# A change to a kernel

A Trainium2 kernel in raw Bass. Each change is traced through the code before it is run; then its result is given, and at the end why.

## The inputs

The reference program's inputs, by name, type and shape:

~~~text
x: float32 [8, 512, 512]
ctx_2048: float32 [8, 64, 512]
mask_BxS2_bk0: bool [8, 64]
L0_ffn_w1: float32 [2048, 512]
L0_ffn_g1: float32 [512]
L0_ffn_w2: float32 [2048, 512]
L0_ffn_g2: float32 [512]
L0_ffn_w3: float32 [512, 2048]
L0_ffn_g3: float32 [2048]
~~~

## The kernel

This version passes the check below. Parts that the changes do not touch are left out, as marked.

~~~python
import math
from contextlib import ExitStack
import concourse.bass as bass
from concourse import mybir
ALU = mybir.AluOpType
ACT = mybir.ActivationFunctionType
AX_X = mybir.AxisListType.X
F32 = mybir.dt.float32
BF16 = mybir.dt.bfloat16
U8 = mybir.dt.uint8
F16 = mybir.dt.float16
I16 = mybir.dt.int16
I8 = mybir.dt.int8
P = 128
NEG = 1e30
LN_EPS = 1e-5
RMS_EPS = 1e-8
ACT_MAX_FLOOR = 1e-4
QMAX = 127.0
LN3 = math.log(3.0)
AF_TOP = ACT_MAX_FLOOR / QMAX
HF_ONE = QMAX
HF_TOP = ACT_MAX_FLOOR / HF_ONE
W_LEAST = 1e-15
def bit_ffn_xattn(nc, x, xT, ctx_rows, mask, maskT, w1T, w2T, w3T, g1, g2, g3, out):
    B, S, D = x.shape
    M = ctx_rows.shape[1]
    H = g3.shape[0]
    KD = D // P
    KH = H // P
    TPB = S // P
    NT = B * TPB
    NCH = 4
    CH = H // NCH
    HB = 8
    HALF = HB * P
    NHALF = H // HALF
    WC = 4
    WN = D * H // P // WC
    SPLIT = B // 2
    assert CH == 512 and KD * 2 == HB and TPB == 4 and 2 * M == P and D == 512
    with ExitStack() as ctx:
        def sb(name, shape, dt=F32):
            return ctx.enter_context(nc.sbuf_tensor(name, shape, dt))
        def ps(name, shape, dt=F32):
            return ctx.enter_context(nc.psum_tensor(name, shape, dt))
        def sem(name):
            return ctx.enter_context(nc.semaphore(name))
        X = sb("X", [P, NT * D])
# ... lines 50 to 92 left out
        ident16 = sb("ident16", [P, P], F16)
# ... lines 94 to 114 left out
        NZ = 4
# ... lines 116 to 126 left out
        q3T = stageB[:, 3 * H:3 * H + H // 2].bitcast(F16).rearrange("p (k q) -> p k q", q=P)
        c3_bytes = stageB[:, 3 * H + H // 2:3 * H + 3 * H // 4].bitcast(I8)
        c3 = c3_bytes.rearrange("p (k q s) -> p k s q", q=P, s=2)
        c3_pairs = c3_bytes.bitcast(F16)
        q3L = gh0[:, 0:H // 2].bitcast(F16).rearrange("p (k q) -> p k q", q=P)
# ... lines 132 to 140 left out
        hsc = sb("hsc", [P, 1])
        S1 = [ps(f"S1_{i}", [P, CH]) for i in range(2)]
        S2 = [ps(f"S2_{i}", [P, CH]) for i in range(2)]
        DN = ps("DN", [P, D])
        R = [ps(f"R{i}", [P, D]) for i in range(2)]
        CT = R[0][:, 0:KD * M]
        TB = ps("TB", [P, D])[:, 0:D // 2].bitcast(F16)
        TB8 = TB.bitcast(I8)
        xP = S1 + S2
        q3P = [bank[:, 0:D // 2].bitcast(F16) for bank in (S1[0], S1[1], S2[0])]
        q3P8 = [bank.bitcast(I8) for bank in q3P]
        s_const_ones = sem("const_ones")
        s_const_mhalf = sem("const_mhalf")
# ... lines 154 to 231 left out
        s_q12_made = sem("q12_made")
# ... lines 233 to 245 left out
        s_h_f = sem("h_f")
        s_h_sc = sem("h_sc")
        s_c3_made = sem("c3_made")
        s_c3_dve = sem("c3_dve")
        s_gh_last = sem("gh_last")
        s_turn3_ps = sem("turn3_ps")
        s_q3_made = sem("q3_made")
        s_q3_ps = sem("q3_ps")
        s_q3_dve = sem("q3_dve")
        s_q3_act = sem("q3_act")
        s_down_top = sem("down_top")
        s_down_ps = sem("down_ps")
        s_x2_made = sem("x2_made")
        s_stored = sem("stored")
        w_in = [[sem(f"w{i + 1}_in_{k}") for k in range(WC)] for i in range(3)]
        def xtile(t):
            return X[:, bass.ds(t * D, D)]
        W1f = W1q[:, :, :, :].rearrange("p c k n -> p (c k n)")
        W2f = W2q[:, :, :, :].rearrange("p c k n -> p (c k n)")
        W3f = W3q[:, :, :].rearrange("p k n -> p (k n)")
        def pairs(rows):
            return rows.rearrange("p (k s) q -> p k s q", s=2)
        def split(cols):
            return cols.rearrange("p (k q s) -> p k s q", q=P, s=2)
        def blocks(cols):
            return cols.rearrange("p (k s q) -> p k s q", q=P, s=2)
        block = ctx.enter_context(nc.Block())
        def batches(eng, slot):
            def four(b, **kw):
                for j in range(TPB):
                    slot(b, j, **kw)
            for j in range(2, TPB):
                slot(0, j, attn=True, prep=True)
            with eng.Fori(1, B - 2) as b:
                four(b, attn=True, prep=True)
            four(B - 2, attn=True)
            for j in range(TPB - 1):
                slot(B - 1, j, last=True)
        def later(t, n=1):
            return not (isinstance(t, int) and t < n)
        @block.sync
        def _(sp):
            def load_ctxc(a):
                if later(a):
                    sp.wait_ge(s_cc_made, a)
                    sp.nop(nofuse=True)
                sp.dma_start(ctxc[:, :], ctx_rows[a]).then_inc(s_ctxc_in, 16)
            def load_ctxr(a):
                if later(a):
                    sp.wait_ge(s_ro_ps, 2 * a)
                    sp.nop(nofuse=True)
                for h in range(2):
                    sp.dma_start(ctxr[h * M:(h + 1) * M, :], ctx_rows[a]).then_inc(s_ctxr_in, 16)
            def load_xT(a):
                if later(a):
                    sp.wait_ge(s_half_ps, a)
                    sp.nop(nofuse=True)
                sp.dma_start(xTs[:, :, :, :].rearrange("p k j q -> p (k j q)"), xT[a]).then_inc(s_xT_in, 16)
            def load_x(a):
                if later(a):
                    sp.wait_ge(s_x_in, a * 16)
                    sp.nop(nofuse=True)
                dst = X[:, bass.ds(a * (TPB * D), TPB * D)]
                sp.dma_start(dst, x[a].rearrange("(p j) d -> p (j d)", p=P)).then_inc(s_x_in, 16)
            def load_w(dst, w, k, landed):
                sp.dma_start(dst[:, k * WN:(k + 1) * WN], w[:, k * WN:(k + 1) * WN]).then_inc(landed, 16)
            def store(b, j, t):
                sp.wait_ge(s_x2_made, t + 1)
                sp.nop(nofuse=True)
                dst = out[b].rearrange("(p j) d -> p j d", p=P)[:, j, :]
                sp.dma_start(dst, xtile(t)).then_inc(s_stored, 16)
            sp.dma_start(mask8T[:, :], maskT).then_inc(s_mask_in, 16)
            sp.dma_start(mask8[:, :], mask.partition_broadcast(P)).then_inc(s_mask_in, 16)
# ... lines 319 to 347 left out
            sp.wait_ge(s_w3_pool, 1)
            def slot(b, j, last=False, attn=False, prep=False):
                t = b * TPB + j
                if j < 2:
                    store(b - 1, j + TPB - 2, t - 2)
                else:
                    store(b, j - 2, t - 2)
                if prep and j == 0:
                    load_ctxc(b + 2)
                    load_x(b + 2)
                if prep and j == 1:
                    load_xT(b + 2)
                if prep and j == 3:
                    load_ctxr(b + 2)
# ... lines 362 to 366 left out
        def _(pool):
# ... lines 368 to 374 left out
            def attention_mean(a):
                pool.wait_ge(s_x_sum, TPB * (a - 1))
                if later(a, 3):
                    pool.wait_ge(s_x_ss, TPB * (a - 2))
                pool.nop(nofuse=True)
                nc.gpsimd.tensor_scalar(xnm[:, :], xsum[:, :], -1.0 / D, 0.0, ALU.mult, ALU.add).then_inc(s_x_nm, 1)
# ... lines 381 to 396 left out
            def stage_a_mean(t, j):
                pool.wait_ge(s_x1_made, t + 1)
                if later(t):
                    pool.wait_ge(s_a_ga, 2 * t)
                    pool.wait_ge(s_a_vs, t)
                pool.nop(nofuse=True)
                nc.gpsimd.tensor_scalar(anm[:, :], x1sum[:, j:j + 1], -1.0 / D, 0.0, ALU.mult, ALU.add).then_inc(s_a_nm, 1)
            def stage_a_root(t, z):
                pool.wait_ge(s_a_vs, t + 1)
                pool.nop(nofuse=True)
                nc.gpsimd.tensor_scalar(avk[:, :], avs[:, :], (1.0 + RMS_EPS) / D * AF_TOP ** 2, RMS_EPS * LN_EPS * AF_TOP ** 2,
                                        ALU.mult, ALU.add).then_inc(s_a_vk, 1)
                pool.wait_ge(s_a_vk, t + 1)
                if later(t, NZ):
                    pool.wait_ge(s_a_f, 2 * (t - NZ + 1))
                nc.gpsimd.tensor_tensor(ak[z][:, :], avk[:, :], mhalf[:, 0:1], ALU.pow).then_inc(s_a_k, 1)
            def stage_a_peak(t, z):
                pool.wait_ge(s_a_am, t + 1)
                pool.wait_ge(s_a_k, t + 1)
                pool.nop(nofuse=True)
                nc.gpsimd.tensor_scalar(aa[z][:, :], am[z][:, :], ak[z][:, :], QMAX, ALU.mult, ALU.max).then_inc(s_a_max, 1)
                pool.wait_ge(s_a_max, t + 1)
            def stage_a_worth(t, z):
                stage_a_peak(t, z)
                if later(t, NZ):
                    pool.wait_ge(s_silu_made, NCH * (t - NZ + 1))
                nc.gpsimd.tensor_tensor(asc[z][:, :], aa[z][:, :], wc[:, 0:2], ALU.mult).then_inc(s_a_sc, 1)
                pool.wait_ge(s_a_sc, t + 1)
                nc.gpsimd.tensor_tensor(asq[z][:, :], asc[z][:, 1:2], mtwo[:, :], ALU.pow).then_inc(s_a_sq, 1)
            def stage_a_worth_gate(t):
                stage_a_peak(t, t)
                pool.nop(nofuse=True)
                nc.gpsimd.tensor_scalar(asc[t][:, 0:1], aa[t][:, 0:1], wc[:, 0:1], 1.0, ALU.mult, ALU.mult)\
                    .then_inc(s_a_sc, 1)
            def stage_a_worth_value(t):
                nc.gpsimd.tensor_scalar(asc[t][:, 1:2], aa[t][:, 1:2], wc[:, 1:2], 1.0, ALU.mult, ALU.mult)\
                    .then_inc(s_a_scv, 1)
                pool.wait_ge(s_a_scv, t + 1)
                nc.gpsimd.tensor_tensor(asq[t][:, :], asc[t][:, 1:2], mtwo[:, :], ALU.pow).then_inc(s_a_sq, 1)
            def quantize_12(t):
                pool.wait_ge(s_a_f, 2 * (t + 1))
                if later(t):
                    pool.wait_ge(s_turn12_ps, t)
                pool.nop(nofuse=True)
                for i in range(2):
                    nc.gpsimd.tensor_scalar(c12[:, :, i], ga[:, i, :], af[:, i:i + 1], 1.0,
                                            ALU.mult, ALU.mult).then_inc(s_c12_made, 1)
            def gain_3(t, n, q):
                pool.wait_ge(s_hp_made, NCH * t + n + 1)
                if later(t, 2):
                    pool.wait_ge(s_c3_made, NHALF * (t - 2) + n * NHALF // NCH + 1)
                elif n == 0:
                    pool.wait_ge(s_w2_act, t + 1)
                part = slice(n * CH, (n + 1) * CH)
                nc.gpsimd.tensor_tensor(gh[q][:, part], hp[:, part], g3b[:, part], ALU.mult).then_inc(s_gh_made, 1)
            def stage_h_root(t, z):
                pool.wait_ge(s_sq_made, NHALF * (t + 1))
                nc.gpsimd.tensor_tensor(hs1[:, :], hss[:, 0:1], hss[:, 1:2], ALU.add).then_inc(s_h_sum, 1)
                pool.wait_ge(s_h_sum, t + 1)
                pool.nop(nofuse=True)
                pool.wait_ge(s_a_sq, t + 1)
                pool.nop(nofuse=True)
                nc.gpsimd.tensor_scalar(hve[:, :], hs1[:, :], HF_TOP ** 2 / H, asq[z][:, :], ALU.mult, ALU.add).then_inc(s_h_ve, 1)
                pool.wait_ge(s_h_ve, t + 1)
                if later(t):
                    pool.wait_ge(s_h_a, t)
                nc.gpsimd.tensor_tensor(hk[:, :], hve[:, :], mhalf[:, 0:1], ALU.pow).then_inc(s_h_k, 1)
            steps = [0]
            def step(ins):
                steps[0] += 1
                ins.then_inc(s_coef_step, 1)
                pool.wait_ge(s_coef_step, steps[0])
# ... lines 469 to 480 left out
            def arctanh_choice(i, n):
                cols = slice(i, i + 1)
                r = ser[:, cols]
                pool.wait_ge(s_coef_ln, n)
                step(nc.gpsimd.tensor_tensor(lns[:, 0, cols], lns[:, 0, cols], lns[:, 1, cols], ALU.subtract))
                if i == 1:
                    step(nc.gpsimd.tensor_scalar(r, lns[:, 0, cols], high[:, cols], r, ALU.mult, ALU.add))
                    nc.gpsimd.tensor_scalar(wc[:, cols], r, W_LEAST, 0.0, ALU.max, ALU.add).then_inc(s_coef_ready, 1)
                else:
                    nc.gpsimd.tensor_scalar(wc[:, cols], lns[:, 0, cols], high[:, cols], r, ALU.mult, ALU.add).then_inc(s_coef_ready, 1)
                pool.wait_ge(s_coef_ready, i + 1)
            def weight_scale(i, src, dst, k, done):
                pool.wait_ge(s_w_inv, i + 1)
                pool.nop(nofuse=True)
                part = slice(k * WN, (k + 1) * WN)
                nc.gpsimd.tensor_scalar(dst[:, part].bitcast(I16), src[:, part], winv[:, i:i + 1], 1.0, ALU.mult, ALU.mult)\
                    .then_inc(done, 1)
# ... lines 498 to 532 left out
            gain_3(1, 2, 1)
            def slot(b, j, last=False, attn=False, prep=False):
                t = b * TPB + j
                ahead = not (last and j >= TPB - 2)
                gain_3(t - 1, 3, (j - 1) % 2)
                stage_h_root(t - 1, (j - 1) % NZ)
                if ahead:
                    stage_a_mean(t + 2, (j + 2) % TPB)
                quantize_12(t + 1)
                stage_a_worth(t + 1, (j + 1) % NZ)
                gain_3(t, 0, j % 2)
                if ahead:
                    stage_a_root(t + 2, (j + 2) % NZ)
                gain_3(t, 1, j % 2)
                if attn and j == 0:
                    attention(b + 1)
                gain_3(t, 2, j % 2)
                if prep and j == 2:
                    attention_mean(b + 2)
# ... lines 552 to 558 left out
        def _(act):
            def x_turned(k):
                act.wait_ge(s_turn_x, k + 1)
                nc.scalar.copy(xTs[:, k, :, :].rearrange("p j q -> p (j q)"), xP[k][:, :]).then_inc(s_xT_turned, 1)
            def attention_ccT(a):
                act.wait_ge(s_ccT_ps, a + 1)
                if later(a):
                    act.wait_ge(s_half_ps, a)
                nc.scalar.copy(ccT[:, :, :].rearrange("p k m -> p (k m)"), CT).then_inc(s_ccT_made, 1)
            def attention_half(a):
                act.wait_ge(s_half_ps, a + 1)
                if later(a):
                    act.wait_ge(s_scores_ps, a)
                nc.scalar.copy(half[:, :], R[1][:, 0:TPB // 2 * P]).then_inc(s_half_made, 1)
            def attention_exp(a):
                act.wait_ge(s_rs_made, a + 1)
                act.wait_ge(s_sd_made, a + 1)
                if later(a):
                    act.wait_ge(s_probT_ps, a)
                for j in range(TPB):
                    nc.scalar.activation(prob[:, j, :], sd[:, j, :], ACT.Exp, scale=rs[:, j:j + 1],
                                         accum_out=psum_p[:, j:j + 1]).then_inc(s_prob_made, 1)
            def attention_probT(a):
                act.wait_ge(s_probT_ps, a + 1)
                nc.scalar.copy(probT[:, :, :].rearrange("p i q -> p (i q)"), R[0][:, 0:TPB // 2 * P])\
                    .then_inc(s_probT_made, 1)
            def x_sum(a, j):
                if j == 0:
                    act.wait_ge(s_x_in, 16 * (a + 1))
                    if later(a, 3):
                        act.wait_ge(s_x_ve, a)
                    act.nop(nofuse=True)
                nc.scalar.activation(junk_x[:, j, :], xtile(a * TPB + j), ACT.Copy, accum_out=xsum[:, j:j + 1])\
                    .then_inc(s_x_sum, 1)
            def x_square(a, j):
                if j == 0:
                    act.wait_ge(s_x_nm, a - 1)
                    act.nop(nofuse=True)
                nc.scalar.activation(junk_x[:, j, :], xtile(a * TPB + j), ACT.Square, bias=xnm[:, j:j + 1],
                                     accum_out=xss[:, j:j + 1]).then_inc(s_x_ss, 1)
            def two(what, a, i):
                for e in range(i, i + 2):
                    what(a, e)
            def stage_a_var(t):
                act.wait_ge(s_a_nm, t + 1)
                if later(t):
                    act.wait_ge(s_a_vk, t)
                nc.scalar.activation(junk_a[:, :], xtile(t), ACT.Square, bias=anm[:, :], accum_out=avs[:, :])\
                    .then_inc(s_a_vs, 1)
            def quantize_3(t, h, q):
                if later(t):
                    act.wait_ge(s_turn3_ps, NHALF * (t - 1) + h + 1)
                elif h == 0:
                    act.wait_ge(s_w2_pool, 1)
                act.wait_ge(s_h_f, t + 1)
                nc.scalar.activation(c3[:, h * HB // 2:(h + 1) * HB // 2, :, :], blocks(gh[q][:, h * HALF:(h + 1) * HALF]),
                                     ACT.Copy, scale=hf[:, :]).then_inc(s_c3_made, 1)
            def turned_12(t, q):
                act.wait_ge(s_turn12_ps, t + 1)
                if later(t, 2):
                    act.wait_ge(s_up2_ps, NCH * (t - 1))
                nc.scalar.copy(q12T[q][:, :, :].rearrange("p (i k) q -> p i k q", i=2),
                               TB8.rearrange("p (k q i) -> p i k q", q=P, i=2)).then_inc(s_q12_made, 1)
            def silu(t, n, z):
                if n == 0:
                    act.wait_ge(s_a_sc, t + 1)
                if later(t) or n >= 2:
                    act.wait_ge(s_hp_made, NCH * t + n - 1)
                act.wait_ge(s_up1_ps, NCH * t + n + 1)
                nc.scalar.activation(sg[n % 2][:, :], S1[n % 2][:, :], ACT.Silu, scale=asc[z][:, 0:1])\
                    .then_inc(s_silu_made, 1)
            def square(t, h):
                act.wait_ge(s_hp_made, NCH * t + (h + 1) * NCH // NHALF)
                if later(t):
                    act.wait_ge(s_h_sum, t)
                nc.scalar.activation(junk[:, h * HALF:(h + 1) * HALF], hp[:, h * HALF:(h + 1) * HALF], ACT.Square,
                                     accum_out=hss[:, h:h + 1]).then_inc(s_sq_made, 1)
            def weight_abs(i, src, k, done, cut=WN):
                act.wait_ge(w_in[i][k], 16)
                unused = (W1f, W2f, W3f)[i]
                part = slice(k * WN, k * WN + cut)
                nc.scalar.activation(unused[:, part], src[:, part], ACT.Abs, accum_out=wabs[:, i, k:k + 1]).then_inc(done, 1)
            def weight_scale(i, src, dst, k, done):
                act.wait_ge(s_w_inv, i + 1)
                part = slice(k * WN, (k + 1) * WN)
                nc.scalar.activation(dst[:, part].bitcast(I16), src[:, part], ACT.Copy, scale=winv[:, i:i + 1]).then_inc(done, 1)
            def logs(c0, c1, n):
                act.wait_ge(s_coef_arg, c1)
                nc.scalar.activation(lns[:, :, c0:c1], arg[:, :, c0:c1], ACT.Ln).then_inc(s_coef_ln, 1)
            def table(c, func):
                nc.scalar.activation(warm[:, c:c + 1], ones[:, 0:1], func)
# ... lines 650 to 694 left out
            weight_scale(2, stageA, W3f, 3, s_w3_act)
            attention_probT(1)
            quantize_3(0, 0, 0)
            logs(2, 3, 2)
            square(1, 0)
            quantize_3(0, 1, 0)
            table(3, ACT.Silu)
            def slot(b, j, last=False, attn=False, prep=False):
                t = b * TPB + j
                silu(t, 0, j % NZ)
                square(t - 1, 1)
                if attn and j == 1:
                    attention_exp(b + 1)
                if prep and j >= 2:
                    two(x_sum if j == 2 else x_square, b + 2, 0)
                if not (last and j >= TPB - 2):
                    stage_a_var(t + 2)
                silu(t, 1, j % NZ)
                if attn and j == 0:
                    attention_ccT(b + 1)
                if attn and j == 1:
                    attention_probT(b + 1)
                if prep and j == 2:
                    two(x_sum, b + 2, 2)
                if attn and j == 0:
                    attention_half(b + 1)
                    two(x_square, b + 1, 2)
                busy = attn and j in (0, 2)
                if not busy:
                    silu(t, 2, j % NZ)
                    turned_12(t + 1, (j + 1) % 2)
                for h in range(NHALF):
                    quantize_3(t - 1, h, (j - 1) % 2)
                if busy:
                    silu(t, 2, j % NZ)
                    turned_12(t + 1, (j + 1) % 2)
                silu(t, 3, j % NZ)
                square(t, 0)
            batches(act, slot)
            t = NT - 1
            silu(t, 0, t % NZ)
            square(t - 1, 1)
            silu(t, 1, t % NZ)
            quantize_3(t - 1, 0, (t - 1) % 2)
            silu(t, 2, t % NZ)
            square(t, 0)
            silu(t, 3, t % NZ)
            square(t, 1)
            act.wait_ge(s_turn3_ps, NHALF * t)
            act.wait_ge(s_h_f, t + 1)
            nc.scalar.activation(c3[:, HB // 2:, :, :], blocks(gh[t % 2][:, HALF:]), ACT.Copy, scale=hf[:, :]).then_inc(s_c3_made, 1)
            act.wait_ge(s_q3_ps, 2)
            nc.scalar.copy(pairs(q3T[:, HB:3 * HB // 2, :]), split(q3P8[1][:, 0:CH])).then_inc(s_q3_act, 1)
        @block.vector
        def _(dve):
            def attention_cc(a):
                dve.wait_ge(s_ctxc_in, 16 * (a + 1))
                nc.vector.bn_stats(cstat[:, :], ctxc[:, :]).then_inc(s_cc_stat, 1)
                dve.wait_ge(s_cc_stat, a + 1)
                dve.nop(nofuse=True)
                nc.vector.bn_aggr(cmean[:, :], cstat[:, :]).then_inc(s_cc_mean, 1)
                dve.wait_ge(s_cc_mean, a + 1)
                if later(a):
                    dve.wait_ge(s_ccT_ps, a)
                nc.vector.tensor_scalar(cc[:, :], ctxc[:, :], cmean[:, 0:1], mcol[:, bass.ds(a, 1)],
                                        ALU.subtract, ALU.mult).then_inc(s_cc_made, 1)
# ... lines 761 to 773 left out
            def attention_softmax(a):
                dve.wait_ge(s_scores_ps, a + 1)
                bias = mbias[:, bass.ds(a, 1), :].broadcast_to([P, TPB, M])
                nc.vector.tensor_tensor(sm[:, :, :], R[1][:, 0:TPB * M].rearrange("p (j m) -> p j m", j=TPB), bias,
                                        ALU.add).then_inc(s_scores_made, 1)
                dve.wait_ge(s_scores_made, a + 1)
                nc.vector.tensor_reduce(smax[:, :], sm[:, :, :], AX_X, ALU.max).then_inc(s_smax_made, 1)
                dve.wait_ge(s_smax_made, a + 1)
                if later(a):
                    dve.wait_ge(s_prob_made, TPB * a)
                nc.vector.tensor_tensor(sd[:, :, :], sm[:, :, :],
                                        smax[:, :].rearrange("p (j o) -> p j o", o=1).broadcast_to([P, TPB, M]),
                                        ALU.subtract).then_inc(s_sd_made, 1)
            def attention_norm(a):
                dve.wait_ge(s_prob_made, TPB * (a + 1))
                nc.vector.reciprocal(rinv[:, :], psum_p[:, :]).then_inc(s_rinv_made, 1)
                dve.wait_ge(s_rinv_made, a + 1)
                nc.vector.tensor_scalar(rval[:, :], rinv[:, :], valid[:, bass.ds(a, 1)], None, ALU.mult)\
                    .then_inc(s_rval_made, 1)
            def attention_x1(a, i):
                if i == 0:
                    dve.wait_ge(s_rval_made, a + 1)
                dve.wait_ge(s_ro_ps, 2 * a + i + 1)
                for e in range(2):
                    xt = xtile(a * TPB + 2 * i + e)
                    c = slice(2 * i + e, 2 * i + e + 1)
                    nc.vector.scalar_tensor_tensor(out=xt, in0=R[e][:, :], scalar=rval[:, c], in1=xt, op0=ALU.mult,
                                                   op1=ALU.add, accum_out=x1sum[:, c]).then_inc(s_x1_made, 1)
            def stage_a_gain(t):
                dve.wait_ge(s_a_nm, t + 1)
                if later(t):
                    dve.wait_ge(s_c12_made, 2 * t)
                for i in range(2):
                    nc.vector.scalar_tensor_tensor(out=ga[:, i, :], in0=xtile(t), scalar=anm[:, :], in1=g12b[:, i, :],
                                                   op0=ALU.add, op1=ALU.mult).then_inc(s_a_ga, 1)
            def stage_a_max(t, z):
                dve.wait_ge(s_a_ga, 2 * (t + 1))
                if later(t, NZ):
                    dve.wait_ge(s_a_max, t - NZ + 1)
                nc.vector.tensor_reduce(am[z][:, :], ga[:, :, :], AX_X, ALU.max, apply_absolute_value=True)\
                    .then_inc(s_a_am, 1)
            def stage_a_factor(t, z):
                dve.wait_ge(s_a_am, t + 1)
                nc.vector.reciprocal(ar[:, :], am[z][:, :]).then_inc(s_a_r, 1)
                dve.wait_ge(s_a_r, t + 1)
                dve.wait_ge(s_a_k, t + 1)
                for i in range(2):
                    nc.vector.tensor_scalar(af[:, i:i + 1], ar[:, i:i + 1], QMAX, ak[z][:, :], ALU.mult, ALU.min)\
                        .then_inc(s_a_f, 1)
            def gate(t, n):
                dve.wait_ge(s_silu_made, NCH * t + n + 1)
                dve.wait_ge(s_up2_ps, NCH * t + n + 1)
                if later(t):
                    dve.wait_ge(s_sq_made, NHALF * (t - 1) + n * NHALF // NCH + 1)
                nc.vector.tensor_tensor(hp[:, n * CH:(n + 1) * CH], sg[n % 2][:, :], S2[n % 2][:, :], ALU.mult)\
                    .then_inc(s_hp_made, 1)
            def max_3(t, n, q):
                dve.wait_ge(s_gh_made, NCH * t + n + 1)
                nc.vector.tensor_reduce(hm[:, n:n + 1], gh[q][:, n * CH:(n + 1) * CH], AX_X, ALU.max,
                                        apply_absolute_value=True).then_inc(s_gh_max, 1)
            def stage_h_top(t):
                dve.wait_ge(s_gh_max, NCH * (t + 1))
                nc.vector.tensor_reduce(hm1[:, :], hm[:, :], AX_X, ALU.max).then_inc(s_h_max, 1)
            def stage_h_factor(t, q, shared=True):
                dve.wait_ge(s_h_max, t + 1)
                nc.vector.reciprocal(hr[:, :], hm1[:, :]).then_inc(s_h_r, 1)
                dve.wait_ge(s_h_r, t + 1)
                dve.wait_ge(s_h_k, t + 1)
                if shared and later(t):
                    dve.wait_ge(s_c3_made, NHALF * t)
                nc.vector.tensor_scalar(hf[:, :], hr[:, :], HF_ONE, hk[:, :], ALU.mult, ALU.min).then_inc(s_h_f, 1)
                nc.vector.tensor_scalar(ha[q][:, :], hm1[:, :], hk[:, :], HF_ONE, ALU.mult, ALU.max).then_inc(s_h_a, 1)
            def worth_3(t, q):
                if later(t):
                    dve.wait_ge(s_x2_made, t)
                dve.wait_ge(s_h_a, t + 1)
                nc.vector.tensor_scalar(hsc[:, :], ha[q][:, :], wc[:, 2:3], None, ALU.mult).then_inc(s_h_sc, 1)
            def result(t, bank=DN):
                dve.wait_ge(s_down_ps, t + 1)
                dve.wait_ge(s_h_sc, t + 1)
                xt = xtile(t)
                nc.vector.scalar_tensor_tensor(out=xt, in0=bank[:, :], scalar=hsc[:, :], in1=xt, op0=ALU.mult,
                                               op1=ALU.add).then_inc(s_x2_made, 1)
            def turned_3(t, h, dst):
                dve.wait_ge(s_turn3_ps, NHALF * t + h + 1)
                if dst is q3T and later(t):
                    dve.wait_ge(s_down_ps if h else s_down_top, t)
                nc.vector.tensor_copy(pairs(dst[:, h * HB:(h + 1) * HB, :]), split(TB8)).then_inc(s_q3_made, 1)
            def weight_abs(i, src, k, done, cut=0):
                dve.wait_ge(w_in[i][k], 16)
                c = k + 1 if cut else k
                nc.vector.tensor_reduce(wabs[:, i, c:c + 1], src[:, k * WN + cut:(k + 1) * WN], AX_X, ALU.add,
                                        apply_absolute_value=True).then_inc(done, 1)
            def weight_mean(i, parts):
# ... lines 868 to 877 left out
                nc.vector.tensor_scalar(arg[:, 1, i:n], wsum[:, i:n], -1.0 / (D * H), 1.0, ALU.mult, ALU.add)\
                    .then_inc(s_coef_arg, 1)
            def weight_scale(i, src, dst, k, done):
                dve.wait_ge(s_w_inv, i + 1)
                part = slice(k * WN, (k + 1) * WN)
                nc.vector.tensor_scalar(dst[:, part].bitcast(I16), src[:, part], winv[:, i:i + 1], None, ALU.mult)\
                    .then_inc(done, 1)
            def weight_clip(dst, k, scaled, n, done):
                dve.wait_ge(scaled, n)
                part = slice(k * WN, (k + 1) * WN)
                nc.vector.tensor_scalar(dst[:, part], dst[:, part].bitcast(I16), -1.0, 1.0, ALU.max, ALU.min).then_inc(done, 1)
            nc.vector.memset(ones[:, :], 1.0).then_inc(s_const_ones, 1)
            dve.wait_ge(s_ident_f, 1)
            nc.vector.tensor_copy(ident16[:, :], identf[:, :]).then_inc(s_ident_h, 1)
            dve.wait_ge(s_mask_in, 32)
            nc.vector.tensor_copy(mcol[:, :], mask8T[:, :]).then_inc(s_mask_ready, 1)
# ... lines 894 to 949 left out
            stage_h_top(0)
            gate(1, 3)
            stage_h_factor(0, 0)
            stage_a_gain(3)
            attention_norm(1)
            stage_a_max(3, 3)
            turned_3(0, 0, q3T)
            weight_scale(2, stageA, W3f, 1, s_w3_dve)
            attention_x1(1, 0)
            max_3(1, 0, 1)
            stage_a_factor(3, 3)
            weight_clip(W3f, 1, s_w3_dve, 1, s_w3_q)
            max_3(1, 1, 1)
            turned_3(0, 1, q3T)
            weight_clip(W3f, 2, s_w3_pool, 1, s_w3_q)
            max_3(1, 2, 1)
            weight_clip(W3f, 3, s_w3_act, 2, s_w3_q)
            dve.wait_ge(s_coef_ready, 3)
            def slot(b, j, last=False, attn=False, prep=False):
                t = b * TPB + j
                ahead = not (last and j >= TPB - 2)
                gate(t, 0)
                if later(t, 3):
                    turned_3(t - 2, 1, q3T)
                max_3(t - 1, 3, (j - 1) % 2)
                stage_h_top(t - 1)
                stage_h_factor(t - 1, (j - 1) % 2)
                if ahead:
                    stage_a_gain(t + 2)
                gate(t, 1)
                if attn and j < 3:
                    stage_a_max(t + 2, (j + 2) % NZ)
                gate(t, 2)
                worth_3(t - 2, j % 2)
                if ahead and not (attn and j < 3):
                    stage_a_max(t + 2, (j + 2) % NZ)
                max_3(t, 0, j % 2)
                result(t - 2)
                gate(t, 3)
                turned_3(t - 1, 0, q3T)
                if attn and j == 0:
                    attention_softmax(b + 1)
                max_3(t, 1, j % 2)
                if ahead:
                    stage_a_factor(t + 2, (j + 2) % NZ)
                if attn and j == 1:
                    attention_norm(b + 1)
                if prep and j == 2:
                    attention_cc(b + 2)
                if attn and j == 3:
                    attention_x1(b + 1, 1)
                max_3(t, 2, j % 2)
                if attn and j == 1:
                    attention_x1(b + 1, 0)
            batches(dve, slot)
            t = NT - 1
            gate(t, 0)
            max_3(t - 1, 3, (t - 1) % 2)
            stage_h_top(t - 1)
            stage_h_factor(t - 1, (t - 1) % 2)
            turned_3(t - 2, 1, q3T)
            dve.wait_ge(s_h_f, t)
            dve.wait_ge(s_turn3_ps, NHALF * (t - 1))
            nc.vector.tensor_scalar(c3[:, HB // 2:, :, :], blocks(gh[(t - 1) % 2][:, HALF:]), hf[:, :], None, ALU.mult)\
                .then_inc(s_c3_dve, 1)
            gate(t, 1)
            worth_3(t - 2, t % 2)
            max_3(t, 0, t % 2)
            turned_3(t - 1, 0, q3L)
            gate(t, 2)
            max_3(t, 1, t % 2)
            turned_3(t - 1, 1, q3L)
            gate(t, 3)
            dve.wait_ge(s_hp_made, NCH * NT)
            nc.vector.tensor_tensor(gh[t % 2][:, 3 * CH:], hp[:, 3 * CH:], g3b[:, 3 * CH:], ALU.mult).then_inc(s_gh_last, 1)
            max_3(t, 2, t % 2)
            dve.wait_ge(s_gh_last, 1)
            nc.vector.tensor_reduce(hm[:, 3:4], gh[t % 2][:, 3 * CH:], AX_X, ALU.max, apply_absolute_value=True)\
                .then_inc(s_gh_max, 1)
            stage_h_top(t)
            dve.wait_ge(s_c3_made, NHALF * (t - 1) + 1)
            dve.wait_ge(s_c3_dve, 1)
            stage_h_factor(t, t % 2, shared=False)
            dve.wait_ge(s_h_f, t + 1)
            dve.wait_ge(s_turn3_ps, NHALF * (t - 1) + 1)
            for i in range(2):
                nc.vector.tensor_scalar(c3[:, 2 * i:2 * i + 2, :, :], blocks(gh[t % 2][:, i * CH:(i + 1) * CH]), hf[:, :], None,
                                        ALU.mult).then_inc(s_c3_dve, 1)
            result(t - 2)
            worth_3(t - 1, (t - 1) % 2)
            for i in range(2):
                dve.wait_ge(s_q3_ps, 1)
                nc.vector.tensor_copy(pairs(q3T[:, i * HB // 2:(i + 1) * HB // 2, :]),
                                      split(q3P8[0][:, i * CH:(i + 1) * CH])).then_inc(s_q3_dve, 1)
            result(t - 1, R[0])
            dve.wait_ge(s_q3_ps, 3)
            nc.vector.tensor_copy(pairs(q3T[:, 3 * HB // 2:, :]), split(q3P8[2][:, 0:CH])).then_inc(s_q3_dve, 1)
            worth_3(t, t % 2)
            result(t)
        @block.tensor
        def _(pe):
            pe.wait_ge(s_ident_f, 1)
            pe.wait_ge(s_const_ones, 1)
            def attention_ccT(a):
                pe.wait_ge(s_cc_made, a + 1)
                if later(a):
                    pe.wait_ge(s_x1_made, TPB * a)
                pe.nop(nofuse=True)
                for k in range(KD):
                    mm = nc.tensor.transpose(CT[:, k * M:(k + 1) * M], cc[:, k * P:(k + 1) * P], identf[0:M, 0:M])
                mm.then_inc(s_ccT_ps, 1)
            def attention_scores(a):
                pe.wait_ge(s_ccT_made, a + 1)
# ... lines 1063 to 1066 left out
                for k in range(KD):
                    if not later(a):
                        pe.wait_ge(s_xT_turned, k + 1)
                    for e in range(2):
                        mm = nc.tensor.matmul(R[1][e * M:(e + 1) * M, 0:TPB // 2 * P], ccT[:, k, :], xTs[:, k, e::2, :],
                                              start=(k == 0), stop=(k == KD - 1), tile_position=(0, e * M))
                mm.then_inc(s_half_ps, 1)
            def turn_x():
                pe.wait_ge(s_x_in, 16)
                for k in range(KD):
                    for j in range(TPB):
                        mm = nc.tensor.transpose(xP[k][:, j * P:(j + 1) * P], X[:, j * D + k * P:j * D + (k + 1) * P],
                                                 identf[:, :])
                    mm.then_inc(s_turn_x, 1)
            def attention_turn(a):
                pe.wait_ge(s_half_made, a + 1)
                for i in range(TPB // 2):
                    mm = nc.tensor.transpose(R[1][:, i * P:(i + 1) * P], half[:, i * P:(i + 1) * P], identf[:, :])
                mm.then_inc(s_scores_ps, 1)
            def attention_probT(a):
                pe.wait_ge(s_prob_made, TPB * (a + 1))
                for i in range(TPB // 2):
                    mm = nc.tensor.transpose(R[0][:, i * P:(i + 1) * P],
                                             prob[:, 2 * i:2 * i + 2, :].rearrange("p j m -> p (j m)"), identf[:, :])
                mm.then_inc(s_probT_ps, 1)
            def attention_readout(a, i):
                if i == 0:
                    pe.wait_ge(s_probT_made, a + 1)
                    pe.wait_ge(s_ctxr_in, 32 * (a + 1))
                else:
                    pe.wait_ge(s_x1_made, TPB * a + 2)
                for e in range(2):
                    mm = nc.tensor.matmul(R[e][:, :], probT[e * M:(e + 1) * M, i, :], ctxr[e * M:(e + 1) * M, :],
                                          start=True, stop=True)
                mm.then_inc(s_ro_ps, 1)
            def weight_total(i, done, parts):
                pe.wait_ge(done, parts)
                if i > 0:
                    pe.wait_ge(s_w_totred, i)
                nc.tensor.matmul(DN[:, 0:parts], ones[:, :], wabs[:, i, 0:parts], start=True, stop=True).then_inc(s_w_tot, 1)
            def up(t, n, q):
                if n == 0:
                    pe.wait_ge(s_q12_made, t + 1)
                for i, (bank, w, wq, done, used) in enumerate(((S1, W1q, s_w1_q, s_up1_ps, s_silu_made),
                                                               (S2, W2q, s_w2_q, s_up2_ps, s_hp_made))):
                    if later(t) or n >= 2:
                        pe.wait_ge(used, NCH * t + n - 1)
                    if not later(t):
                        pe.wait_ge(wq, n + 1)
                    for k in range(KD):
                        mm = nc.tensor.matmul(bank[n % 2][:, :], q12T[q][:, i * KD + k, :], w[:, n, k, :],
                                              start=(k == 0), stop=(k == KD - 1))
                    mm.then_inc(done, 1)
            def turn_12(t):
                pe.wait_ge(s_c12_made, 2 * (t + 1))
                if later(t, 3):
                    pe.wait_ge(s_q3_made, NHALF * (t - 2))
                elif t > 0:
                    pe.wait_ge(s_q12_made, t)
                for k in range(HB // 2):
                    mm = nc.tensor.transpose(TB[:, k * P:(k + 1) * P], c12_pairs[:, k * P:(k + 1) * P], ident16[:, :])
                mm.then_inc(s_turn12_ps, 1)
            def turn_half(t, h, final=False):
                if final and h == 1:
                    pe.wait_ge(s_c3_dve, 1)
                else:
                    pe.wait_ge(s_c3_made, NHALF * t + h + 1)
                if final and h == 0:
                    pe.wait_ge(s_q3_made, NHALF * t)
                elif h == 0:
                    pe.wait_ge(s_q12_made, t + 3)
                else:
                    pe.wait_ge(s_q3_made, NHALF * t + 1)
                for k in range(HB // 2):
                    at = h * HB // 2 + k
                    mm = nc.tensor.transpose(TB[:, k * P:(k + 1) * P], c3_pairs[:, at * P:(at + 1) * P], ident16[:, :])
                mm.then_inc(s_turn3_ps, 1)
            def turn_3(h):
                if h == 1:
                    pe.wait_ge(s_c3_made, NHALF * (NT - 1))
                for k in range(h * HB // 2, (h + 1) * HB // 2):
                    if h == 0 and k % 2 == 0:
                        pe.wait_ge(s_c3_dve, 2 + k // 2)
                    bank, place = ((0, 0), (0, 2), (1, 0), (2, 0))[k // 2]
                    place += k % 2
                    mm = nc.tensor.transpose(q3P[bank][:, place * P:(place + 1) * P], c3_pairs[:, k * P:(k + 1) * P],
                                             ident16[:, :])
                    if k in (3, 5, 7):
                        mm.then_inc(s_q3_ps, 1)
            def down(t, first=0, count=WC, turned=False, bank=DN, src=q3T):
                quarter = KH // WC
                if first == 0 and later(t) and not turned and bank is DN:
                    pe.wait_ge(s_x2_made, t)
                if first == 0 and turned:
                    pe.wait_ge(s_x2_made, t - 1)
                for g in range(first, first + count):
                    if turned and g == 2:
                        pe.wait_ge(s_q3_act, 1)
                    elif turned:
                        pe.wait_ge(s_q3_dve, g + 1 if g < 2 else 3)
                    elif g % 2 == 0:
                        pe.wait_ge(s_q3_made, NHALF * t + g // 2 + 1)
                    if not later(t):
                        pe.wait_ge(s_w3_q, g + 1)
                    for k in range(g * quarter, (g + 1) * quarter):
                        mm = nc.tensor.matmul(bank[:, :], src[:, k, :], W3q[:, k, :], start=(k == 0), stop=(k == KH - 1))
                    if g == 1:
                        mm.then_inc(s_down_top, 1)
                    if g == 3:
                        mm.then_inc(s_down_ps, 1)
            for i in range(20):
                nc.tensor.matmul(DN[:, 0:P], ones[:, :], ones[:, :], start=True, stop=True)
# ... lines 1179 to 1199 left out
            weight_total(2, s_w3_abs, WC)
            up(1, 2, 1)
            attention_turn(1)
            up(1, 3, 1)
            attention_probT(1)
            attention_readout(1, 0)
            turn_half(0, 0)
            pe.wait_ge(s_w_totred, 3)
            def slot(b, j, last=False, attn=False, prep=False):
                t = b * TPB + j
                q = j % 2
                a = b + 1
                up(t, 0, q)
                turn_half(t - 2, 1)
                down(t - 2, 0, 1)
                up(t, 1, q)
                if attn and j == 0:
                    attention_ccT(a)
                down(t - 2, 1, 1)
                if attn and j == 0:
                    attention_scores(a)
                if attn and j == 1:
                    attention_probT(a)
                if attn and j == 2:
                    attention_readout(a, 1)
                up(t, 2, q)
                turn_12(t + 1)
                down(t - 2, 2, 2)
                if attn and j == 0:
                    attention_turn(a)
                up(t, 3, q)
                if attn and j == 1:
                    attention_readout(a, 0)
                turn_half(t - 1, 0)
            batches(pe, slot)
            t = NT - 1
            up(t, 0, t % 2)
            turn_half(t - 2, 1)
            down(t - 2, 0, 1)
            up(t, 1, t % 2)
            turn_half(t - 1, 0, final=True)
            up(t, 2, t % 2)
            turn_half(t - 1, 1, final=True)
            up(t, 3, t % 2)
            down(t - 2, 1, 3)
            down(t - 1, 0, 3, bank=R[0], src=q3L)
            turn_3(0)
            down(t - 1, 3, 1, bank=R[0], src=q3L)
            turn_3(1)
            down(t, turned=True)
def kernel(**inputs):
# ... lines 1251 to 1253 left out
    P_ = 128
# ... lines 1255 to 1258 left out
    def blocks(w, chunks):
        K, N = w.shape
        w = w.reshape(K // P_, P_, chunks, N // chunks).transpose(1, 2, 0, 3)
        return np.ascontiguousarray(w).reshape(P_, K // P_ * N)
# ... lines 1263 to 1276 left out
    args = [nc.dram_tensor(f"in_{n}", a.shape, mybir.dt.from_np(a.dtype), kind="ExternalInput").ap()
            for n, a in arrays.items()]
    out = nc.dram_tensor("out_x2", (Bn, Sn, Dn), F32, kind="ExternalOutput").ap()
# ... lines 1280 to 1283 left out
~~~

## The check

Each version is built for the chip and then run in the instruction-level simulator with its race detector on. The run must end, and the outputs must be finite and agree with the reference within bounds. A version can fail by a data race, a semaphore race, a deadlock, NaN or inf, wrong values, a read of memory that it has not written, or a refusal by the build. The simulator fills memory that was never written with NaN and refuses most reads of bytes that still belong to an earlier tile. The race detector takes semaphore waits and drains, with what follows from them, as order. Queue order serves between TensorE's matmuls and transposes, except in the row-tile case below; on another engine it does not order a compute instruction's write after an earlier compute instruction's read, whatever the distance. It also counts as data races, when nothing orders them, two engines on one PSUM bank and 32-partition quadrant, reads included; two matmuls from different row tiles of one tiling mode into one bank and quadrant; and two Pool instructions in which different Q7 cores both read or both write the same 16 partitions, the cores being counted from each operand's start partition. A wait on an engine's compute instruction covers its earlier compute instructions. Most reads of SBUF or PSUM bytes last written under another tensor's name are refused, padding included.

## Change 1, to the kernel above

~~~diff
--- before.py
+++ after.py
@@ -144,7 +144,7 @@
         DN = ps("DN", [P, D])
         R = [ps(f"R{i}", [P, D]) for i in range(2)]
         CT = R[0][:, 0:KD * M]
-        TB = ps("TB", [P, D])[:, 0:D // 2].bitcast(F16)
+        TB = ps("TB", [P, D])[:, :].bitcast(F16)
         TB8 = TB.bitcast(I8)
         xP = S1 + S2
         q3P = [bank[:, 0:D // 2].bitcast(F16) for bank in (S1[0], S1[1], S2[0])]
@@ -249,7 +249,8 @@
         s_c3_dve = sem("c3_dve")
         s_gh_last = sem("gh_last")
         s_turn3_ps = sem("turn3_ps")
-        s_q3_made = sem("q3_made")
+        s_q3_top = sem("q3_top")
+        s_q3_low = sem("q3_low")
         s_q3_ps = sem("q3_ps")
         s_q3_dve = sem("q3_dve")
         s_q3_act = sem("q3_act")
@@ -607,7 +608,7 @@
                     .then_inc(s_a_vs, 1)
             def quantize_3(t, h, q):
                 if later(t):
-                    act.wait_ge(s_turn3_ps, NHALF * (t - 1) + h + 1)
+                    act.wait_ge(s_turn3_ps, t)
                 elif h == 0:
                     act.wait_ge(s_w2_pool, 1)
                 act.wait_ge(s_h_f, t + 1)
@@ -618,7 +619,12 @@
                 if later(t, 2):
                     act.wait_ge(s_up2_ps, NCH * (t - 1))
                 nc.scalar.copy(q12T[q][:, :, :].rearrange("p (i k) q -> p i k q", i=2),
-                               TB8.rearrange("p (k q i) -> p i k q", q=P, i=2)).then_inc(s_q12_made, 1)
+                               TB8[:, 0:2 * D].rearrange("p (k q i) -> p i k q", q=P, i=2)).then_inc(s_q12_made, 1)
+            def turned_low(t, dst):
+                act.wait_ge(s_turn3_ps, t + 1)
+                if dst is q3T and later(t):
+                    act.wait_ge(s_down_ps, t)
+                nc.scalar.copy(pairs(dst[:, HB:, :]), split(TB8[:, HALF:])).then_inc(s_q3_low, 1)
             def silu(t, n, z):
                 if n == 0:
                     act.wait_ge(s_a_sc, t + 1)
@@ -698,6 +704,7 @@
             logs(2, 3, 2)
             square(1, 0)
             quantize_3(0, 1, 0)
+            turned_low(0, q3T)
             table(3, ACT.Silu)
             def slot(b, j, last=False, attn=False, prep=False):
                 t = b * TPB + j
@@ -730,6 +737,7 @@
                     turned_12(t + 1, (j + 1) % 2)
                 silu(t, 3, j % NZ)
                 square(t, 0)
+                turned_low(t - 1, q3T)
             batches(act, slot)
             t = NT - 1
             silu(t, 0, t % NZ)
@@ -737,10 +745,11 @@
             silu(t, 1, t % NZ)
             quantize_3(t - 1, 0, (t - 1) % 2)
             silu(t, 2, t % NZ)
+            turned_low(t - 1, q3L)
             square(t, 0)
             silu(t, 3, t % NZ)
             square(t, 1)
-            act.wait_ge(s_turn3_ps, NHALF * t)
+            act.wait_ge(s_turn3_ps, t)
             act.wait_ge(s_h_f, t + 1)
             nc.scalar.activation(c3[:, HB // 2:, :, :], blocks(gh[t % 2][:, HALF:]), ACT.Copy, scale=hf[:, :]).then_inc(s_c3_made, 1)
             act.wait_ge(s_q3_ps, 2)
@@ -854,11 +863,11 @@
                 xt = xtile(t)
                 nc.vector.scalar_tensor_tensor(out=xt, in0=bank[:, :], scalar=hsc[:, :], in1=xt, op0=ALU.mult,
                                                op1=ALU.add).then_inc(s_x2_made, 1)
-            def turned_3(t, h, dst):
-                dve.wait_ge(s_turn3_ps, NHALF * t + h + 1)
+            def turned_top(t, dst):
+                dve.wait_ge(s_turn3_ps, t + 1)
                 if dst is q3T and later(t):
-                    dve.wait_ge(s_down_ps if h else s_down_top, t)
-                nc.vector.tensor_copy(pairs(dst[:, h * HB:(h + 1) * HB, :]), split(TB8)).then_inc(s_q3_made, 1)
+                    dve.wait_ge(s_down_top, t)
+                nc.vector.tensor_copy(pairs(dst[:, 0:HB, :]), split(TB8[:, 0:HALF])).then_inc(s_q3_top, 1)
             def weight_abs(i, src, k, done, cut=0):
                 dve.wait_ge(w_in[i][k], 16)
                 c = k + 1 if cut else k
@@ -953,14 +962,13 @@
             stage_a_gain(3)
             attention_norm(1)
             stage_a_max(3, 3)
-            turned_3(0, 0, q3T)
             weight_scale(2, stageA, W3f, 1, s_w3_dve)
             attention_x1(1, 0)
             max_3(1, 0, 1)
             stage_a_factor(3, 3)
             weight_clip(W3f, 1, s_w3_dve, 1, s_w3_q)
             max_3(1, 1, 1)
-            turned_3(0, 1, q3T)
+            turned_top(0, q3T)
             weight_clip(W3f, 2, s_w3_pool, 1, s_w3_q)
             max_3(1, 2, 1)
             weight_clip(W3f, 3, s_w3_act, 2, s_w3_q)
@@ -969,8 +977,6 @@
                 t = b * TPB + j
                 ahead = not (last and j >= TPB - 2)
                 gate(t, 0)
-                if later(t, 3):
-                    turned_3(t - 2, 1, q3T)
                 max_3(t - 1, 3, (j - 1) % 2)
                 stage_h_top(t - 1)
                 stage_h_factor(t - 1, (j - 1) % 2)
@@ -986,7 +992,7 @@
                 max_3(t, 0, j % 2)
                 result(t - 2)
                 gate(t, 3)
-                turned_3(t - 1, 0, q3T)
+                turned_top(t - 1, q3T)
                 if attn and j == 0:
                     attention_softmax(b + 1)
                 max_3(t, 1, j % 2)
@@ -1007,18 +1013,16 @@
             max_3(t - 1, 3, (t - 1) % 2)
             stage_h_top(t - 1)
             stage_h_factor(t - 1, (t - 1) % 2)
-            turned_3(t - 2, 1, q3T)
             dve.wait_ge(s_h_f, t)
-            dve.wait_ge(s_turn3_ps, NHALF * (t - 1))
+            dve.wait_ge(s_turn3_ps, t - 1)
             nc.vector.tensor_scalar(c3[:, HB // 2:, :, :], blocks(gh[(t - 1) % 2][:, HALF:]), hf[:, :], None, ALU.mult)\
                 .then_inc(s_c3_dve, 1)
             gate(t, 1)
             worth_3(t - 2, t % 2)
             max_3(t, 0, t % 2)
-            turned_3(t - 1, 0, q3L)
             gate(t, 2)
             max_3(t, 1, t % 2)
-            turned_3(t - 1, 1, q3L)
+            turned_top(t - 1, q3L)
             gate(t, 3)
             dve.wait_ge(s_hp_made, NCH * NT)
             nc.vector.tensor_tensor(gh[t % 2][:, 3 * CH:], hp[:, 3 * CH:], g3b[:, 3 * CH:], ALU.mult).then_inc(s_gh_last, 1)
@@ -1031,7 +1035,7 @@
             dve.wait_ge(s_c3_dve, 1)
             stage_h_factor(t, t % 2, shared=False)
             dve.wait_ge(s_h_f, t + 1)
-            dve.wait_ge(s_turn3_ps, NHALF * (t - 1) + 1)
+            dve.wait_ge(s_turn3_ps, t)
             for i in range(2):
                 nc.vector.tensor_scalar(c3[:, 2 * i:2 * i + 2, :, :], blocks(gh[t % 2][:, i * CH:(i + 1) * CH]), hf[:, :], None,
                                         ALU.mult).then_inc(s_c3_dve, 1)
@@ -1120,26 +1124,24 @@
             def turn_12(t):
                 pe.wait_ge(s_c12_made, 2 * (t + 1))
                 if later(t, 3):
-                    pe.wait_ge(s_q3_made, NHALF * (t - 2))
+                    pe.wait_ge(s_q3_top, t - 2)
+                    pe.wait_ge(s_q3_low, t - 2)
                 elif t > 0:
                     pe.wait_ge(s_q12_made, t)
                 for k in range(HB // 2):
                     mm = nc.tensor.transpose(TB[:, k * P:(k + 1) * P], c12_pairs[:, k * P:(k + 1) * P], ident16[:, :])
                 mm.then_inc(s_turn12_ps, 1)
-            def turn_half(t, h, final=False):
-                if final and h == 1:
+            def turn_row(t, final=False):
+                if final:
+                    pe.wait_ge(s_c3_made, NHALF * t + 1)
                     pe.wait_ge(s_c3_dve, 1)
+                    pe.wait_ge(s_q3_top, t)
+                    pe.wait_ge(s_q3_low, t)
                 else:
-                    pe.wait_ge(s_c3_made, NHALF * t + h + 1)
-                if final and h == 0:
-                    pe.wait_ge(s_q3_made, NHALF * t)
-                elif h == 0:
+                    pe.wait_ge(s_c3_made, NHALF * (t + 1))
                     pe.wait_ge(s_q12_made, t + 3)
-                else:
-                    pe.wait_ge(s_q3_made, NHALF * t + 1)
-                for k in range(HB // 2):
-                    at = h * HB // 2 + k
-                    mm = nc.tensor.transpose(TB[:, k * P:(k + 1) * P], c3_pairs[:, at * P:(at + 1) * P], ident16[:, :])
+                for k in range(HB):
+                    mm = nc.tensor.transpose(TB[:, k * P:(k + 1) * P], c3_pairs[:, k * P:(k + 1) * P], ident16[:, :])
                 mm.then_inc(s_turn3_ps, 1)
             def turn_3(h):
                 if h == 1:
@@ -1165,7 +1167,7 @@
                     elif turned:
                         pe.wait_ge(s_q3_dve, g + 1 if g < 2 else 3)
                     elif g % 2 == 0:
-                        pe.wait_ge(s_q3_made, NHALF * t + g // 2 + 1)
+                        pe.wait_ge(s_q3_low if g else s_q3_top, t + 1)
                     if not later(t):
                         pe.wait_ge(s_w3_q, g + 1)
                     for k in range(g * quarter, (g + 1) * quarter):
@@ -1203,14 +1205,14 @@
             up(1, 3, 1)
             attention_probT(1)
             attention_readout(1, 0)
-            turn_half(0, 0)
             pe.wait_ge(s_w_totred, 3)
             def slot(b, j, last=False, attn=False, prep=False):
                 t = b * TPB + j
                 q = j % 2
                 a = b + 1
                 up(t, 0, q)
-                turn_half(t - 2, 1)
+                if not later(t, 3):
+                    turn_row(t - 2)
                 down(t - 2, 0, 1)
                 up(t, 1, q)
                 if attn and j == 0:
@@ -1230,16 +1232,14 @@
                 up(t, 3, q)
                 if attn and j == 1:
                     attention_readout(a, 0)
-                turn_half(t - 1, 0)
+                turn_row(t - 1)
             batches(pe, slot)
             t = NT - 1
             up(t, 0, t % 2)
-            turn_half(t - 2, 1)
             down(t - 2, 0, 1)
             up(t, 1, t % 2)
-            turn_half(t - 1, 0, final=True)
             up(t, 2, t % 2)
-            turn_half(t - 1, 1, final=True)
+            turn_row(t - 1, final=True)
             up(t, 3, t % 2)
             down(t - 2, 1, 3)
             down(t - 1, 0, 3, bank=R[0], src=q3L)
~~~

### Trace

1. The hunks, in the diff's order.
 - `TB`: its view grows from 512 to 1024 f16 columns, which is one whole 2 KiB bank. `TB8` becomes 2048 bytes wide.
 - Semaphores: `s_q3_made` is split into `s_q3_top` and `s_q3_low`.
 - ACT `quantize_3`: waits `s_turn3_ps >= t` in place of a per-half count.
 - ACT `turned_12`: reads `TB8[:, 0:2 * D]`. New `turned_low` copies `TB8[:, HALF:]` to `dst[:, HB:, :]`. It is called once in the prologue, at each slot's end, and once in the tail with `q3L`. The tail wait becomes `s_turn3_ps >= t`.
 - DVE: `turned_3` becomes `turned_top`, reading `TB8[:, 0:HALF]`. Second-half calls are removed and the tail waits are recounted.
 - PE: `turn_12` waits both new semaphores. `turn_half` becomes `turn_row` (8 transposes, one increment). `down` picks its semaphore by `g`. Slots and tail call `turn_row`.

2. Shapes. H = 4·512 = 2048, HB = 8, HALF = 1024, P = 128. `turn_row` writes f16 columns 0..1023, which is 2048 bytes, exactly one bank. `TB8[:, 0:1024]` splits as k=4, q=128, s=2. `dst[:, 0:8, :]` pairs as k=4, s=2, q=128, which matches. `TB8[:, 1024:]` and `dst[:, 8:, :]` match likewise. `turned_12` takes 1024 bytes as k=4, q=128, i=2, as before. Each transpose writes an even unit-step f16 run, so the pairing rule on the Trainium skill's PSUM page is kept. ACT may read int8 from PSUM and writes SBUF, so the new operand is legal.

3. Does the prologue still progress? `turn_row(0)` now runs in slot t=2, because `later(2, 3)` is false, after `up(2, 0)`. That `up` waits `s_q12_made >= 3`, `s_silu_made >= 7` and `s_hp_made >= 7`. DVE issues `gate(1, 3)` well before `turned_top(0, q3T)`. The lines that make q12 row 2 and silu row 1 are left out, so their exact place cannot be printed. `turn_row(0)` needs `s_c3_made >= 2`, from `quantize_3(0, 0, 0)` and `quantize_3(0, 1, 0)`, both ahead of `turned_low(0, q3T)` on ACT. No visible cycle arises. The PE wait `s_w_totred >= 3` belongs to DVE's weight reduction; its lines are partly left out.

4. Trip t=2. PE runs `turn_row(0)` and `down(0, 0, 1)`, later `turn_12(3)`, which waits `s_q3_top >= 1` and `s_q3_low >= 1`. Both readers of row 0 are therefore finished before TB is overwritten. At the slot's end `turn_row(1)` waits `s_c3_made >= 4` and `s_q12_made >= 4`. ACT supplies these through `quantize_3(1, 0/1)`, whose wait is `s_turn3_ps >= 1`, and `turned_12(3)`. Then `turned_low(1)` waits `s_turn3_ps >= 2` and `s_down_ps >= 1`, given by `down(0, 2, 2)` in the same slot. This closes: the write side of TB is guarded.

5. Middle trip t. `turn_12(t + 1)` waits top and low at t-1, which cover row t-2; these copies stand in slot t-1 on DVE and ACT. `turn_row(t - 1)` waits `s_q12_made >= t + 2`, which covers `turned_12(t + 1)`. `down(t - 2, 2, 2)` waits `s_q3_low >= t - 1`. Counts and progress agree.

6. Who reads TB at one time? DVE `turned_top(t)` has `dve.wait_ge(s_turn3_ps, t + 1)` and reads bytes 0..1023 of the TB bank on 128 partitions. ACT `turned_low(t)` has `act.wait_ge(s_turn3_ps, t + 1)` and reads bytes 1024..2047 of the same bank on the same partitions. Both are released by the single increment of `turn_row(t)`. The question is whether another line orders the two.

7. Top before low? In slot t the last ACT waits ahead of `turned_low(t - 1)` are those of `silu(t, 3)` (`s_hp_made >= 4t + 2`, `s_up1_ps`) and `square(t, 0)` (`s_hp_made >= 4t + 2`, `s_h_sum >= t`). That `s_hp_made` count is reached at `gate(t, 1)`, earlier on DVE than `turned_top(t - 1)`. The other waits are PE's `s_turn3_ps >= t` and `s_down_ps >= t - 1`. PE's `turn_row(t - 1)` itself waits only on c3 and q12, which precede the copy. Nothing on ACT waits on `s_q3_top`.

8. Low before top? DVE reaches `turned_top(t - 1)` after `gate(t, 3)`, which needs `s_silu_made >= 4t + 4`. That increment comes from `silu(t, 3)`, ahead of `turned_low(t - 1)` on ACT, so it does not cover it. `s_down_top >= t - 1` comes from `down(t - 2, 1, 1)`, before `turn_row(t - 1)`. Nothing on DVE waits on `s_q3_low`. The two reads are unordered both ways.

9. Could disjoint columns excuse them? The Trainium skill's PSUM page says ScalarE-read with VectorE-read on one bank and quadrant raises the collision, even at disjoint columns. The check counts reads too. In the passing code both halves were read by DVE alone, and `turned_12` on ACT was separated through `s_q12_made` and `s_q3_made`.

10. Row 0: ACT's `turned_low(0, q3T)` follows `quantize_3(0, 1, 0)`; DVE's `turned_top(0, q3T)` follows `max_3(1, 1, 1)`. The printed waits between them again name only earlier work, such as `s_gh_made` and `s_w3_dve`. The pair is open on its first occurrence.

11. Tail, with L = NT-1 odd. `turn_row(L - 1, final=True)` waits top and low at L-1, which the slots reach. `turned_top(L - 1, q3L)` writes f32 columns 0..511 of `gh0` and `turned_low(L - 1, q3L)` writes 512..1023. Row L-1's readers of `gh0` precede `s_c3_made` or `s_h_f`, so no clash in SBUF. DVE's c3 upper-half write waits `s_turn3_ps >= L - 1`, covering `turn_row(L - 2)`. The TB pair is again unordered here.

12. Weighing: progress, counts, shapes and destinations close on the printed lines. The concurrent ACT and DVE reads of the TB bank have no order between them for any row, whatever the timing, and row 0 meets this first. The forecast is a data race in the form of a PSUM bank conflict.

Verdict before the run: it fails with a data race (chance of passing: 3 in 100).

### Result

The version failed with a data race.

~~~text
PsumBankConflict: PSUM bank conflict (core 0): Activation READ(TB) and the earlier DVE READ(TB) both use PSUM bank 7, partitions 0-31, and nothing orders them: the earlier instruction is DVE instruction #123 and engine Activation is only synchronized with DVE instructions through #107.
Prior Instruction I-2298 : DVE TensorCopy wait:S[turn3_ps]>=1 out=[dt.float16@stageB_set+12288:[[16384, 128], [1, 1024]]] in=[dt.int8@TB_set:[[2048, 128], [256, 4], [1, 2], [2, 128]]]  update:S[q3_top]++1
Current Instruction I-1369 : ACT TensorCopy wait:S[turn3_ps]>=1 out=[dt.float16@stageB_set+13312:[[16384, 128], [1, 1024]]] in=[dt.int8@TB_set+1024:[[2048, 128], [256, 4], [1, 2], [2, 128]]]  update:S[q3_low]++1
~~~

## Trying a fix

Steps 6 to 10 found it; step 10 names row 0. DVE #123 is `turned_top(0, q3T)`, ACT's copy at `TB_set+1024` is `turned_low(0, q3T)`, both released by `turn3_ps>=1`, while ACT covers DVE only through #107. A wait on `s_q3_top` inside `turned_low` orders every row, tail included.

~~~diff
--- before.py
+++ after.py
@@ -622,4 +622,5 @@
                                TB8[:, 0:2 * D].rearrange("p (k q i) -> p i k q", q=P, i=2)).then_inc(s_q12_made, 1)
             def turned_low(t, dst):
+                act.wait_ge(s_q3_top, t + 1)
                 act.wait_ge(s_turn3_ps, t + 1)
                 if dst is q3T and later(t):
~~~

`turned_low` now follows the same row's `turned_top`; `turn_12` and the final `turn_row` already wait for both. The new risk is a cycle. In slot t, DVE before `turned_top(t - 1)` needs ACT only up to `silu(t, 3)`, which precedes `turned_low(t - 1)`; in the tail only up to `silu(t, 2)`. At row 0 the message shows DVE's copy coming first. Counts agree. A hidden second race in the regrouped waits or unprinted prologue remains possible, but passing is likely. Chance of passing: 88 in 100.

The patched version passed the check.

The run confirms that the added `s_q3_top` wait orders the two TB reads in every row and that no cycle follows; the patched version was not run on a chip. It cures the fault, keeps the full-bank `turn_row` and the ACT share, and gives up the overlap of `turned_top` and `turned_low` of one row. The forecast's bound for the tail, "only up to `silu(t, 2)`", partly rests on left-out Pool lines.

## Why change 1 failed

The rule that decides is stated by the check and by the Trainium skill's PSUM page: two engines may not access one bank and 32-partition quadrant unordered, reads included.

In the passing kernel DVE alone copied both row halves in `turned_3`. ACT's `turned_12` read was kept apart by PE's waits on `s_q3_made` and `s_q12_made`.

On a chip the page measured ScalarE-read with VectorE-read raising `PSUM_COLLISION` and mostly wrong data, so overlapping copies would do harm; this kernel was not run there.

The trace in hindsight. Steps 6 to 8 decided it and hold. Step 10 named row 0 as the first pair, and the message confirms it. Step 3's progress through the prologue and step 10's full wait list touch left-out lines; the first result confirms the missing order for row 0, and the patched version's run ended without a deadlock. Step 11's account of the readers of `gh0` leaves out DVE's tail write of the upper half of `c3`, which signals `s_c3_dve`; it reads columns from 1024 on, outside `q3L`, so no clash follows. The tail pair of step 11 was not reached by the message; the wait inside `turned_low` covers it too. No second fault showed.

To carry over. When a PSUM bank that one engine evacuated is split between ScalarE and VectorE within a 32-partition quadrant, look for a wait, or a chain of waits, that makes one copy follow the other's completion. A shared wait on the TensorE producer does not give that order, and disjoint columns of the bank do not replace it.
